# A change to a kernel

A Trainium2 kernel in Tile for eight cores. Each change is traced through the code before it is run; then its result is given, and at the end why.

## The inputs

From the reference program:

~~~python
kernel_name = 'mk_adj_preln_d1_adj_r2_12b02e'
~~~

The reference program's inputs, by name, type and shape, before any split over the cores:

~~~text
x: bfloat16 [8, 1024, 256]
adj: bfloat16 [8, 1024, 1024]
L0_gnn_W1: bfloat16 [512, 256]
L0_gnn_b1: bfloat16 [512]
L0_gnn_gamma: bfloat16 [512]
L0_gnn_beta: bfloat16 [512]
L0_gnn_W2: bfloat16 [256, 512]
L0_gnn_b2: bfloat16 [256]
~~~

## The kernel

This version passes the check below.

~~~python
from concourse import bass, mybir
import concourse.tile as tile
from concourse.masks import make_identity
from concourse.libnrt import get_dma_mask_from_physical, logical_to_physical_core_id, PhysicalAddress
F32 = mybir.dt.float32
BF16 = mybir.dt.bfloat16
I32 = mybir.dt.int32
ACT = mybir.ActivationFunctionType
OP = mybir.AluOpType
ENG = mybir.EngineType
MESH = ("core_a", "core_b", "hbm")
P = 128
KB = 8
D = 256
HID = 512
EPS = 1e-5
TINY = 1.1754944e-38
def input_shard_spec():
    return {"x": (MESH, None, None), "adj": (MESH, None, None)}
def kernel(tc, ins, outs):
    nc = tc.nc
    x, adj = ins["x"], ins["adj"]
    W1, b1 = ins["L0_gnn_W1"], ins["L0_gnn_b1"]
    gamma, beta = ins["L0_gnn_gamma"], ins["L0_gnn_beta"]
    W2, b2 = ins["L0_gnn_W2"], ins["L0_gnn_b2"]
    out = outs[0]
    out_v = out.rearrange("r (k p) d -> p r k d", p=P)
    pe, dve, act, pool = nc.tensor, nc.vector, nc.scalar, nc.gpsimd
    with (
        tc.sbuf_pool(name="sb", bufs=1) as sb,
        tc.sbuf_pool(name="wk", bufs=3) as wk,
        tc.psum_pool(name="ps", bufs=1) as ps,
    ):
        every = [sb.tile([P, 8, D], BF16, name=f"every{k}") for k in range(KB)]
        y = [sb.tile([P, D], BF16, name=f"y{k}") for k in range(KB)]
        x_sb = sb.tile([P, KB, D], BF16, name="x_sb")
        adj_sb = [sb.tile([P, KB, D], BF16, name=f"adj{q}") for q in range(4)]
        x_v = x[0].rearrange("(k p) d -> p k d", p=P)
        adj_v = adj[0].rearrange("(k p) e -> p k e", p=P)
        b1_sb = sb.tile([4, P], BF16, name="b1_sb")
        gamma_b = sb.tile([P, HID], BF16, name="gamma_b")
        w2_sb = sb.tile([P, 2, HID], BF16, name="w2_sb")
        wrow = sb.tile([P, 1024], BF16, name="wrow")
        beta_b = sb.tile([P, HID], BF16, name="beta_b")
        b2_b = sb.tile([P, D], BF16, name="b2_b")
        ident = sb.tile([P, P], BF16, name="ident")
        ones = sb.tile([P, 1], BF16, name="ones")
        epsc = sb.tile([P, 1], F32, name="epsc")
        junkw = sb.tile([P, 512], BF16, name="junkw")
        h_sb = sb.tile([P, KB, D + 8], BF16, name="h_sb")
        mv = sb.tile([P, KB, 2], F32, name="mv")
        rs = sb.tile([P, KB], F32, name="rs")
        nmr = sb.tile([P, KB], F32, name="nmr")
        H = sb.tile([P, KB, 1024], BF16, name="H")
        HT = sb.tile([P, KB, 1024], BF16, name="HT")
        deg = sb.tile([P, KB], F32, name="deg")
        Be = sb.tile([P, KB], F32, name="Be")
        m1 = sb.tile([P, KB, D], BF16, name="m1")
        Ds = sb.tile([P, KB], F32, name="Ds")
        Dr = sb.tile([P, KB], F32, name="Dr")
        Dn = sb.tile([P, KB], F32, name="Dn")
        Dnh = sb.tile([P, KB], BF16, name="Dnh")
        Dnb = sb.tile([P, 1024], F32, name="Dnb")
        Dc = sb.tile([P, 2, KB], F32, name="Dc")
        rows = sb.tile([1, 3, HID], BF16, name="rows")
        orow = sb.tile([1, P], BF16, name="orow")
        dprod = sb.tile([P, KB, 1024], BF16, name="dprod")
        nwmean = sb.tile([P, 2], F32, name="nwmean")
        vec = sb.tile([P, 4], F32, name="vec")
        w1t = sb.tile([P, 2, HID], BF16, name="w1t")
        w2g = sb.tile([P, 2, HID], BF16, name="w2g")
        w2n = sb.tile([P, 2, HID], BF16, name="w2n")
        wsum = sb.tile([P, 2], F32, name="wsum")
        w2c = sb.tile([P, 4, D], BF16, name="w2c")
        vcol = sb.tile([P, 2], F32, name="vcol")
        vch = sb.tile([P, 2], BF16, name="vch")
        v_b = sb.tile([P, D], F32, name="v_b")
        base = sb.tile([P, KB, D], F32, name="base")
        xb = sb.tile([P, KB, D], F32, name="xb")
        tT = sb.tile([P, 2, 1024], BF16, name="tT")
        rT = sb.tile([P, 4, 1024], BF16, name="rT")
        r2T = sb.tile([P, 4, 1024], BF16, name="r2T")
        xw2 = sb.tile([P, KB, D], BF16, name="xw2")
        mean = sb.tile([P, KB], F32, name="mean")
        var = sb.tile([P, KB], F32, name="var")
        rstd = sb.tile([P, KB], F32, name="rstd")
        m2 = sb.tile([P, KB, D], BF16, name="m2")
        Hb = lambda k, e: H[:, k, e * P : (e + 1) * P]
        b1c = lambda hb: vec[:, hb : hb + 1]
        def acc(shape, name, dt=F32):
            return ps.tile(shape, dt, name=name, tag="acc", bufs=6)
        def side(shape, name, dt=F32):
            return ps.tile(shape, dt, name=name, tag="side", bufs=2)
        def load(eng, t, src):
            eng.dma_start(out=t, in_=src)
        def bn(k):
            st = wk.tile([P, 6], F32, name="bst")
            dve.bn_stats(st[:], x_sb[:, k, :])
            return st
        def aggr(k, st):
            dve.bn_aggr(mv[:, k, :], st[:])
        def ln_root(lo, hi):
            act.activation(rs[:, lo:hi], mv[:, lo:hi, 1], ACT.Sqrt, bias=epsc[:])
        def ln_coef(lo, hi):
            dve.reciprocal(rs[:, lo:hi], rs[:, lo:hi])
            dve.scalar_tensor_tensor(nmr[:, lo:hi], mv[:, lo:hi, 0], -1.0, rs[:, lo:hi], OP.mult, OP.mult)
        def norm_pool(k):
            pool.tensor_scalar(h_sb[:, k, 0:D], x_sb[:, k, :], rs[:, k : k + 1], nmr[:, k : k + 1], OP.mult, OP.add)
            pool.tensor_scalar(h_sb[:, k, 0:D], h_sb[:, k, 0:D], 0.0, None, OP.max)
        def norm_act(k):
            act.activation(h_sb[:, k, 0:D], x_sb[:, k, :], ACT.Relu, bias=nmr[:, k : k + 1], scale=rs[:, k : k + 1])
        def norm_dve(k):
            dve.tensor_scalar(h_sb[:, k, 0:D], x_sb[:, k, :], rs[:, k : k + 1], nmr[:, k : k + 1], OP.mult, OP.add)
            dve.tensor_scalar(h_sb[:, k, 0:D], h_sb[:, k, 0:D], 0.0, None, OP.max)
        def compare(q):
            dve.tensor_scalar(H[:, :, q * D : (q + 1) * D], adj_sb[q][:], 0.0, None, OP.not_equal)
        def transpose_load(g):
            c, e = g // 2 * 512, g % 2 * 4
            nc.sync.dma_start_transpose(out=HT[:, e : e + 4, c : c + 512], in_=adj[0, c : c + 512, e * P : (e + 4) * P])
        def transpose_compare(g):
            c, e = g // 2 * 512, g % 2 * 4
            dve.tensor_scalar(HT[:, e : e + 4, c : c + 512], HT[:, e : e + 4, c : c + 512], 0.0, None, OP.not_equal)
        sps = {}
        def s_mm(e, lo, hi):
            if lo == 0:
                sps[e] = acc([P, D + 1], "sp")
            for k in range(lo, hi):
                pe.matmul(sps[e][:], lhsT=Hb(k, e), rhs=h_sb[:, k, 0 : D + 1], start=k == 0, stop=k == KB - 1)
        def s_out(e):
            dve.tensor_scalar(deg[:, e : e + 1], sps[e][:, D : D + 1], 1.0, None, OP.max)
            dve.reciprocal(Be[:, e : e + 1], deg[:, e : e + 1])
            act.activation(m1[:, e, :], sps[e][:, 0:D], ACT.Copy, scale=Be[:, e : e + 1])
        def d_row(k):
            dve.scalar_tensor_tensor(dprod[:, k, :], H[:, k, :], 1.0, wrow[:], OP.mult, OP.mult, accum_out=Dc[:, 0, k : k + 1])
        def d_prod(eng, k, lo=0, hi=1024):
            eng.tensor_tensor(dprod[:, k, lo:hi], H[:, k, lo:hi], wrow[:, lo:hi], OP.mult)
        def d_sum(k, lo=0, hi=1024):
            act.activation(dprod[:, k, lo:hi], dprod[:, k, lo:hi], ACT.Copy, accum_out=Dc[:, lo // 512, k : k + 1])
        tps = {}
        def t_mm(ch, db, lo, hi):
            if lo == 0:
                tps[ch, db] = acc([P, 512], "tps")
            for e in range(lo, hi):
                pe.matmul(tps[ch, db][:], lhsT=m1[:, e, db * P : (db + 1) * P], rhs=HT[:, e, ch * 512 : (ch + 1) * 512], start=e == 0, stop=e == KB - 1)
        def t_out(ch, db):
            cs = slice(ch * 512, (ch + 1) * 512)
            dve.tensor_tensor(tT[:, db, cs], tps[ch, db][:], Dnb[:, cs], OP.mult)
        def dn_row(ch):
            dps = side([P, 512], "dps")
            for j in range(4):
                k = ch * 4 + j
                pe.matmul(dps[:, j * P : (j + 1) * P], lhsT=Dnh[:, k : k + 1].to_broadcast([P, P]), rhs=ident[:], start=j == 0, stop=j == 3)
            act.copy(Dnb[:, ch * 512 : (ch + 1) * 512], dps[:])
        def r_group(ch, hb):
            cs = slice(ch * 512, (ch + 1) * 512)
            rps = acc([P, 512], "rps")
            for db in range(2):
                pe.matmul(rps[:], lhsT=w1t[:, db, hb * P : (hb + 1) * P], rhs=tT[:, db, cs], start=db == 0, stop=db == 1)
            act.activation(rT[:, hb, cs], rps[:], ACT.Relu, bias=b1c(hb))
            dve.tensor_tensor(r2T[:, hb, cs], rT[:, hb, cs], rT[:, hb, cs], OP.mult)
        def stats(ch):
            ks = slice(ch * 4, ch * 4 + 4)
            stat = side([P, 2, 4], "stat")
            for q, src in ((0, rT), (1, r2T)):
                for j in range(4):
                    k = ch * 4 + j
                    for hb in range(4):
                        pe.matmul(stat[:, q, j : j + 1], lhsT=src[:, hb, k * P : (k + 1) * P], rhs=ones[:], start=q == 0 and j == 0 and hb == 0, stop=q == 1 and j == 3 and hb == 3)
            dve.tensor_scalar(mean[:, ks], stat[:, 0, :], 1.0 / HID, None, OP.mult)
            dve.tensor_tensor(var[:, ks], mean[:, ks], mean[:, ks], OP.mult)
            dve.scalar_tensor_tensor(var[:, ks], stat[:, 1, :], 1.0 / HID, var[:, ks], OP.mult, OP.subtract)
            dve.tensor_scalar(var[:, ks], var[:, ks], 0.0, None, OP.max)
            act.activation(rstd[:, ks], var[:, ks], ACT.Sqrt, bias=epsc[:])
            dve.reciprocal(rstd[:, ks], rstd[:, ks])
        def xw2_mm(k):
            xps = acc([P, D], "xps")
            for hb in range(4):
                pe.matmul(xps[:], lhsT=rT[:, hb, k * P : (k + 1) * P], rhs=w2c[:, hb, :], start=hb == 0, stop=hb == 3)
            return xps
        def xw2_out(k, xps):
            if k % 2 == 0:
                act.activation(xw2[:, k, :], xps[:], ACT.Copy, scale=rstd[:, k : k + 1])
            else:
                dve.tensor_scalar(xw2[:, k, :], xps[:], rstd[:, k : k + 1], None, OP.mult)
        mps = {}
        def m_mm(e, lo, hi):
            if lo == 0:
                mps[e] = (side if e == 1 else acc)([P, D], "mps")
            for k in range(lo, hi):
                pe.matmul(mps[e][:], lhsT=Hb(k, e), rhs=xw2[:, k, :], start=k == 0, stop=k == KB - 1)
        def m_out(e):
            dve.scalar_tensor_tensor(m2[:, e, :], mps[e][:], Be[:, e : e + 1], v_b[:], OP.mult, OP.add)
        with tc.manual_schedule(engines={ENG.SP, ENG.PE, ENG.DVE, ENG.Activation, ENG.Pool}):
            row = lambda v: v.rearrange("(o d) -> o d", o=1)
            load(nc.sync, x_sb[:, 0:2, :], x_v[:, 0:2, :])
            load(nc.sync, x_sb[:, 2:4, :], x_v[:, 2:4, :])
            load(nc.sync, adj_sb[0][:], adj_v[:, :, 0:D])
            load(nc.sync, x_sb[:, 4:8, :], x_v[:, 4:8, :])
            load(nc.sync, adj_sb[1][:], adj_v[:, :, D : 2 * D])
            load(nc.sync, rows[:, 0:2, :].rearrange("o a d -> o (a d)"), adj[0, 0:1, :])
            load(nc.sync, rows[:, 2, :], row(gamma))
            load(nc.sync, b1_sb[:], b1.rearrange("(a p) -> a p", p=P))
            for q in range(2, 4):
                load(nc.sync, adj_sb[q][:], adj_v[:, :, q * D : (q + 1) * D])
            transpose_load(0)
            transpose_load(1)
            load(nc.sync, w2_sb[:], W2.rearrange("(a p) d -> p a d", p=P))
            transpose_load(2)
            transpose_load(3)
            nc.sync.dma_start_transpose(out=w1t[:], in_=W1[:, :])
            load(nc.sync, beta_b[:], row(beta).to_broadcast([P, HID]))
            load(nc.sync, b2_b[:], row(b2).to_broadcast([P, D]))
            dve.memset(junkw[:], 0.0)
            dve.memset(epsc[:], EPS)
            act.activation(rstd[:, 0:1], epsc[:], ACT.Sqrt, bias=epsc[:])
            dve.memset(orow[:], 1.0)
            make_identity(nc, ident[:])
            pool.memset(h_sb[:, :, D : D + 1], 1.0)
            pool.memset(ones[:], 1.0)
            pool.memset(Dc[:], 0.0)
            def warm(n):
                wps = side([P, 512], "wps")
                for i in range(n):
                    pe.matmul(wps[:], lhsT=junkw[:, 0:P], rhs=junkw[:], start=True, stop=True)
            warm(11)
            st = {}
            st[0], st[1] = bn(0), bn(1)
            aggr(0, st[0])
            aggr(1, st[1])
            ln_root(0, 2)
            st[2] = bn(2)
            ln_coef(0, 2)
            norm_act(0)
            st[3] = bn(3)
            aggr(2, st[2])
            aggr(3, st[3])
            ln_root(2, 4)
            norm_act(1)
            compare(0)
            ln_coef(2, 4)
            norm_act(2)
            norm_pool(3)
            st[4], st[5] = bn(4), bn(5)
            aggr(4, st[4])
            aggr(5, st[5])
            ln_root(4, 6)
            st[6] = bn(6)
            ln_coef(4, 6)
            norm_act(4)
            norm_pool(5)
            compare(1)
            st[7] = bn(7)
            aggr(6, st[6])
            aggr(7, st[7])
            ln_root(6, 8)
            ln_coef(6, 8)
            norm_act(6)
            norm_dve(7)
            for k in range(4):
                s_mm(0, k, k + 1)
                s_mm(1, k, k + 1)
            s_mm(2, 0, 4)
            s_mm(3, 0, 4)
            for i, dst in enumerate((wrow[:, 0:512], wrow[:, 512:1024], gamma_b[:])):
                bps = (acc if i == 2 else side)([P, 512], "bps")
                pe.matmul(bps[:], lhsT=orow[:], rhs=rows[:, i, :], start=True, stop=True)
                act.copy(dst, bps[:])
            vps = acc([P, 4], "vps", BF16)
            pe.transpose(vps[:], b1_sb[:], ident[0:4, 0:4])
            act.copy(vec[:], vps[:])
            for e in range(4):
                s_mm(e, 4, KB)
            for k in range(5, KB):
                d_prod(pool, k, 0, 512)
            compare(2)
            s_out(0)
            s_out(1)
            compare(3)
            s_out(2)
            s_out(3)
            for k in range(5, KB):
                d_prod(pool, k, 512, 1024)
            d_prod(pool, 4)
            for e in range(4, KB):
                s_mm(e, 0, KB)
            d_prod(dve, 2)
            transpose_compare(0)
            s_out(4)
            d_sum(2)
            d_prod(dve, 3)
            s_out(5)
            d_sum(3)
            for k in range(5, KB):
                d_sum(k, 0, 512)
            s_out(6)
            s_out(7)
            transpose_compare(1)
            d_row(0)
            d_row(1)
            for k in range(5, KB):
                d_sum(k, 512, 1024)
            d_sum(4)
            transpose_compare(2)
            dve.tensor_tensor(Ds[:], Dc[:, 0, :], Dc[:, 1, :], OP.add)
            dve.tensor_scalar(Dr[:], Ds[:], TINY, None, OP.max)
            dve.reciprocal(Dr[:], Dr[:])
            dve.scalar_tensor_tensor(Dn[:], Ds[:], 0.0, Dr[:], OP.is_gt, OP.mult)
            dve.tensor_copy(Dnh[:], Dn[:])
            transpose_compare(3)
            t_mm(0, 0, 0, 4)
            t_mm(0, 1, 0, 4)
            t_mm(0, 0, 4, 8)
            t_mm(0, 1, 4, 8)
            t_mm(1, 0, 0, 4)
            t_mm(1, 1, 0, 4)
            dn_row(0)
            t_out(0, 0)
            t_out(0, 1)
            dn_row(1)
            t_mm(1, 0, 4, 8)
            t_mm(1, 1, 4, 8)
            t_out(1, 0)
            t_out(1, 1)
            for a in range(2):
                pool.tensor_tensor(w2g[:, a, :], w2_sb[:, a, :], gamma_b[:], OP.mult)
                act.activation(w2n[:, a, :], w2g[:, a, :], ACT.Copy, accum_out=wsum[:, a : a + 1])
            act.mul(nwmean[:], wsum[:], -1.0 / HID)
            for a in range(2):
                act.activation(w2n[:, a, :], w2g[:, a, :], ACT.Identity, bias=nwmean[:, a : a + 1])
                nc.sync.dma_start_transpose(out=w2c[:, :, a * P : (a + 1) * P], in_=w2n[:, a, :])
            vprod = []
            for a in range(2):
                t = sb.tile([P, HID], F32, name=f"vprod{a}")
                pool.tensor_tensor(t[:], w2_sb[:, a, :], beta_b[:], OP.mult)
                vprod.append(t)
            pool.tensor_tensor(xb[:], x_sb[:], b2_b[:].unsqueeze(1).to_broadcast([P, KB, D]), OP.add)
            pool.tensor_tensor(base[:], xb[:], h_sb[:, :, 0:D], OP.add)
            for hb in range(4):
                r_group(0, hb)
            r_group(1, 0)
            r_group(1, 1)
            stats(0)
            r_group(1, 2)
            r_group(1, 3)
            for a in range(2):
                act.activation(vprod[a][:], vprod[a][:], ACT.Copy, accum_out=vcol[:, a : a + 1])
            act.copy(vch[:], vcol[:])
            for k in range(4):
                xw2_out(k, xw2_mm(k))
            stats(1)
            for k in range(4, 8):
                xw2_out(k, xw2_mm(k))
            m_mm(0, 0, 4)
            vps2 = side([P, D], "vps2")
            for a in range(2):
                pe.matmul(vps2[:, a * P : (a + 1) * P], lhsT=vch[:, a : a + 1].to_broadcast([P, P]), rhs=ident[:], start=a == 0, stop=a == 1)
            act.copy(v_b[:], vps2[:])
            m_mm(1, 0, 4)
            m_mm(2, 0, 4)
            for e in range(3):
                m_mm(e, 4, 8)
                m_out(e)
            for e in range(3, KB):
                m_mm(e, 0, KB)
                m_out(e)
            for k in range(KB):
                yps = acc([P, D], "yps")
                for e in range(KB):
                    pe.matmul(yps[:], lhsT=HT[:, e, k * P : (k + 1) * P], rhs=m2[:, e, :], start=e == 0, stop=e == KB - 1)
                dve.scalar_tensor_tensor(y[k][:], yps[:], Dn[:, k : k + 1], base[:, k, :], OP.mult, OP.add)
        with tc.collective(replica_groups=[list(range(8))], shared_outs=[t[:] for t in every], sems=KB) as cc:
            for arm in tc.SwitchCoreId([ENG.Pool, ENG.SP], n=256):
                rank = arm.logical % 8
                src = int(arm) % 128
                dst = logical_to_physical_core_id(arm.logical - rank, arm.node_id_4, trn_type="TRN2")
                if rank == 0:
                    cc.wait_entry_barrier(synchronizes=[t[:] for t in every])
                    inc = 0
                    for r in range(1, 8):
                        other = logical_to_physical_core_id(arm.logical + r, arm.node_id_4, trn_type="TRN2")
                        inc += get_dma_mask_from_physical(other, dst).bit_count()
                    for k in range(2):
                        nc.sync.dma_start(out=out_v[:, 0, k, :], in_=y[k][:])
                    for k in range(KB):
                        if k >= 2:
                            nc.sync.dma_start(out=out_v[:, 0, k, :], in_=y[k][:])
                        cc.wait_inc(cc.sems[k], inc, acquire=[every[k][:]])
                        nc.sync.dma_start(out=out_v[:, 1:8, k, :], in_=every[k][:, 1:8, :])
                else:
                    pa = PhysicalAddress.from_phys(dst, node_id=arm.node_id_4)
                    mask = get_dma_mask_from_physical(src, dst)
                    for k in range(KB):
                        cc.remote_dma(
                            every[k][:, rank, :], y[k][:], remote_sem=cc.sems[k],
                            pid=pa.pnc, routing_id=pa.rid, dma_engine_mask=mask,
                        )
~~~

## The check

Each version is built for the chip and then run in the instruction-level simulator with its race detector on. The run must end, and the outputs must be finite and agree with the reference within bounds. A version can fail by a data race, a semaphore race, a deadlock, NaN or inf, wrong values, a read of memory that it has not written, or a refusal by the build. The simulator fills memory that was never written with NaN and refuses most reads of bytes that still belong to an earlier tile. Tile gives a tile its slot at its first write; tiles of one tag take their slots in the order in which the code first writes them, while other ready work may be reordered; a deadlock over slots is found when the kernel is built.

## Change 1, to the kernel above

~~~diff
--- before.py
+++ after.py
@@ -64,6 +64,7 @@
         Dc = sb.tile([P, 2, KB], F32, name="Dc")
         rows = sb.tile([1, 3, HID], BF16, name="rows")
         orow = sb.tile([1, P], BF16, name="orow")
+        negs = sb.tile([P, KB], F32, name="negs")
         dprod = sb.tile([P, KB, 1024], BF16, name="dprod")
         nwmean = sb.tile([P, 2], F32, name="nwmean")
         vec = sb.tile([P, 4], F32, name="vec")
@@ -102,8 +103,8 @@
         def ln_root(lo, hi):
             act.activation(rs[:, lo:hi], mv[:, lo:hi, 1], ACT.Sqrt, bias=epsc[:])
         def ln_coef(lo, hi):
-            dve.reciprocal(rs[:, lo:hi], rs[:, lo:hi])
-            dve.scalar_tensor_tensor(nmr[:, lo:hi], mv[:, lo:hi, 0], -1.0, rs[:, lo:hi], OP.mult, OP.mult)
+            pool.tensor_tensor(rs[:, lo:hi], negs[:, lo:hi], rs[:, lo:hi], OP.divide)
+            pool.tensor_tensor(nmr[:, lo:hi], mv[:, lo:hi, 0], rs[:, lo:hi], OP.mult)
         def norm_pool(k):
             pool.tensor_scalar(h_sb[:, k, 0:D], x_sb[:, k, :], rs[:, k : k + 1], nmr[:, k : k + 1], OP.mult, OP.add)
             pool.tensor_scalar(h_sb[:, k, 0:D], h_sb[:, k, 0:D], 0.0, None, OP.max)
@@ -217,6 +218,7 @@
             make_identity(nc, ident[:])
             pool.memset(h_sb[:, :, D : D + 1], 1.0)
             pool.memset(ones[:], 1.0)
+            pool.memset(negs[:], -1.0)
             pool.memset(Dc[:], 0.0)
             def warm(n):
                 wps = side([P, 512], "wps")
~~~

### Trace

1. Hunks in order.
 - Hunk 1 adds `negs`, an SBUF tile `[P, KB]` F32 in pool `sb`, 32 bytes per partition of data.
 - Hunk 2 moves `ln_coef` from `dve` to `pool`. `rs[:, lo:hi]` becomes `negs / rs`, and `nmr` becomes `mv[:, lo:hi, 0] * rs`. The calls cover (0,2), (2,4), (4,6), (6,8).
 - Hunk 3 adds `pool.memset(negs[:], -1.0)` between the memsets of `ones` and `Dc`.
 - No PSUM bank, pool tag, explicit semaphore or core-to-core transfer changes.

2. Is `negs` written before its first read? `pool.memset(negs[:], -1.0)` covers all 8 columns and is issued before `warm(11)`. The first `ln_coef(0, 2)` comes later on the same Pool queue. The Trainium skill's GPSIMD page warns that consecutive Pool instructions are not a barrier between the Q7 cores, but core k owns partitions 16k..16k+15. Both the memset and the divide cover all 128 partitions without crossing, so each core reads only what it wrote itself. Tile also tracks the dependency between the two tile accesses. This read is covered.

3. Are the new operands legal? `negs`, `rs`, `nmr` and `mv` are all `sb` tiles in F32, so Pool touches no PSUM. The shapes agree: `negs[:, 0:2]`, `rs[:, 0:2]` and `mv[:, 0:2, 0]` are each `[P, 2]`, the last with a step of two floats. The output of the divide is the very slice that is its second input, element on element. Whether Pool accepts `OP.divide` in `tensor_tensor` the Trainium skill does not say; no printed line refuses it.

4. Does the move to Pool leave a cross-engine access unordered? `rs` is written by `act.activation(rs[:, lo:hi], ..., ACT.Sqrt, ...)`, then by Pool, then read by Activation in `norm_act`, by Pool in `norm_pool` and by DVE in `norm_dve`. Tile generates the semaphores from these accesses. `mv` comes from `dve.bn_aggr`, and Pool's second instruction reads it as a tracked dependency. All of it lies outside `tile_critical`, so the edges exist.

5. Could the moved work close a cycle of waits? Pool order is memsets, `ln_coef(0,2)`, `ln_coef(2,4)`, `norm_pool(3)`, `ln_coef(4,6)`, `norm_pool(5)`, `ln_coef(6,8)`, then `d_prod`. `ln_coef(0,2)` needs `ln_root(0, 2)`, which Activation issues before `norm_act(0)`. `ln_coef(2,4)` needs `ln_root(2, 4)`, which follows `norm_act(0)`; that needs only the first Pool pair. `ln_coef(6,8)` needs `aggr(6)` and `aggr(7)`, which DVE issues without waiting for Pool. Last, `norm_dve(7)` waits for `ln_coef(6,8)`. Every wait points backwards in issue order, so there is no cycle.

6. Is the arithmetic the same? Before: after `ln_root`, rs = s = sqrt(var + eps); then rs = 1/s, and nmr = mean · (-1) · (1/s) = -mean/s. After: rs = -1/s, and nmr = mean · (-1/s) = -mean/s. So `nmr` keeps its value while `rs` changes sign.

7. Do the consumers account for the new sign? `norm_act` reads `bias=nmr[:, k : k + 1], scale=rs[:, k : k + 1]` under Relu, and computes relu(scale · x + bias). With x = 2, mean = 0.5, s = 1: before, relu(2 - 0.5) = 1.5; after, relu(-2 - 0.5) = 0. With x = -2: before, 0; after, relu(2 - 0.5) = 1.5. `norm_pool` for k = 3 and 5, and `norm_dve` for k = 7, use the same `OP.mult, OP.add` with the same `rs`, followed by max with 0. No line outside `ln_coef` negates `rs`, and none of these helpers is in the diff. Blocks 0, 1, 2, 4 and 6 take the Activation path, so every block k = 0..7 is affected.

8. Does the error reach an output? `pool.tensor_tensor(base[:], xb[:], h_sb[:, :, 0:D], OP.add)` adds `h_sb` directly, and `base` is an addend of every `y[k]`. `s_mm` also uses `h_sb` as its moving operand. For a near-zero mean, relu(xhat) becomes roughly relu(-xhat), a difference of |xhat| per element, of order one.

9. Can a NaN come first? s is at least sqrt(1e-5), about 0.003, so -1/s stays finite, near -316 at worst. The later variance is clamped with max 0, and the degree division has its own clamp of 1.0. Values remain finite.

10. Weighing: the flipped sign of `rs` is certain on every schedule and touches the whole output. A refusal of the Pool divide is the only earlier event conceivable, and nothing printed supports it. Races, cycles and unwritten reads close above. The forecast is a run that ends with finite but wrong outputs.

Verdict before the run: it gives wrong values (chance of passing: 3 in 100).

### Result

The version was refused by the build.

~~~text
AssertionError: tensor_tensor on nc.gpsimd: divide with in0 dt.float32, in1 dt.float32 and out dt.float32 has no Pool-engine datapath: with a floating-point out the Pool engine runs only pow, or add, subtract and mult on floating-point inputs (neuron-cc: NCC_IBIR766 "the Pool engine only supports pow/add/subtract/mult for float TensorTensor", or NCC_IXCG966 / NCC_IXCG083 when in0 is a 32- or 64-bit integer); use nc.vector.tensor_tensor
~~~

## Trying a fix

The message refuses a `tensor_tensor` on `nc.gpsimd` with `divide`, both inputs and the output float32: with a floating-point output Pool runs only pow, add, subtract and mult. The only such line is the first of `ln_coef`, `negs / rs` with `OP.divide`; step 3 saw no line that refuses it. The other Pool `tensor_tensor` lines use mult or add. Behind it stands the wrong sign of steps 6 and 7: `negs / rs` gives -1/s, and the consumers need scale 1/s and bias -mean/s. A repair on Pool has to supply both values with allowed operations. `rs` raised to `negs` is s to the power -1, which is 1/s; mean times `negs`, times `rs`, is -mean/s. Mending `ln_coef` alone serves `norm_act`, `norm_pool` and `norm_dve`, and keeps the work off the Vector engine.

~~~diff
--- before.py
+++ after.py
@@ -104,6 +104,7 @@
             act.activation(rs[:, lo:hi], mv[:, lo:hi, 1], ACT.Sqrt, bias=epsc[:])
         def ln_coef(lo, hi):
-            pool.tensor_tensor(rs[:, lo:hi], negs[:, lo:hi], rs[:, lo:hi], OP.divide)
-            pool.tensor_tensor(nmr[:, lo:hi], mv[:, lo:hi, 0], rs[:, lo:hi], OP.mult)
+            pool.tensor_tensor(rs[:, lo:hi], rs[:, lo:hi], negs[:, lo:hi], OP.pow)
+            pool.tensor_tensor(nmr[:, lo:hi], mv[:, lo:hi, 0], negs[:, lo:hi], OP.mult)
+            pool.tensor_tensor(nmr[:, lo:hi], nmr[:, lo:hi], rs[:, lo:hi], OP.mult)
         def norm_pool(k):
             pool.tensor_scalar(h_sb[:, k, 0:D], x_sb[:, k, :], rs[:, k : k + 1], nmr[:, k : k + 1], OP.mult, OP.add)
~~~

The message itself names pow and mult as running on Pool, and the inputs stay float32. The base s is positive, at least sqrt(1e-5), so the power is finite. Each Pool core reads only its own partitions, and every wait still points backwards. No tile is added. The new risks are the operand order of pow, where a reversed one would raise -1 to a fraction and give NaN, and its rounding. Both look small. Chance of passing: 90 in 100.

The patched version passed the check.

The run confirms that the build accepts `OP.pow` and `OP.mult` on Pool here, and that the order base `rs`, exponent `negs` gives values within bounds; the patched version was not run on a chip. The patch cures the fault and mends the sign with it, though no run tested the sign alone. All of `ln_coef` stays on Pool; the price is a third Pool instruction in each of its four calls.

## Why change 1 failed

The message supplies the rule that decides the case: whether Pool can run a `tensor_tensor` depends on the operation together with the dtypes, not on shapes and memory alone, and a floating-point divide lies outside what it runs. Before the change the reciprocal in `ln_coef` ran on `dve`, and Pool's own `tensor_tensor` calls were multiplications and additions, so the rule was never touched.

The sign fault behind the refusal was never run by itself. Its rule is that when a helper's result changes sign, every consumer that depends on the sign must change with it, or the sign must be restored before they read it.

On a chip. The build refuses this version, so no program exists and nothing reaches a chip.

The trace in hindsight. Step 3 went wrong. It reached the deciding question, whether Pool accepts `OP.divide` in `tensor_tensor`, and closed it on silence: "no printed line refuses it". Step 10 repeated this when it called a refusal the "only earlier event conceivable" and set it aside, though a build refusal precedes any value.

The printed kernel gave a signal: each of its own `pool.tensor_tensor` calls uses `OP.mult` or `OP.add`, and so does `d_prod` when it is given `pool`; the reciprocals go to `dve`. That pattern does not prove the rule, but it marks the divide as the one untested operation on that engine, and so called for a higher chance of a refusal.

Steps 6 and 7 hold on recount. The fault they describe is real in the code, but the refusal comes before it. The patched version keeps `rs` positive and negates the mean instead, so its pass agrees with them without proving them.

To carry over. When a change puts a `tensor_tensor` with a floating-point output on Pool, check the operation and the input dtypes against what Pool runs (pow, or add, subtract and mult on floating-point inputs) before checking values; a divide is refused at the build.
